# Mamba block, causal attention and top-2 mixture-of-experts feed-forward layers

A Trainium2 kernel in raw Bass, and a series of changes to it. Each change is traced through the code, then its result is given.

The kernel runs in phases: a Mamba block with routing, an expert phase, an attention phase with routing, and a combine phase that mixes expert outputs back into the rows. Each phase opens one block in which the engines run their own programs, unrolled in part and looped with `Fori` over pairs of rows or of expert turns. Many buffers in SBUF and PSUM are kept in two copies chosen by parity, and rows travel between phases through DRAM tensors such as `k.slots`, `k.results`, `k.x1` and `k.x3`. Order across engines comes from semaphores, most of them wrapped in `Count`: `need(eng, row, n)` waits for `(row + ahead) * per + n`, and `grant` adds `per * ahead` at the start so that early waits have something to pass on.

## The inputs

The reference program's inputs, by name, type and shape:

~~~text
L0_attn_a_x: float32 [16, 512, 256]
L0_attn_a_in_proj_w: float32 [256, 1024]
L0_attn_a_in_proj_b: float32 [1024]
L0_attn_a_conv_w: float32 [512, 1, 4]
L0_attn_a_conv_b: float32 [512]
L0_attn_a_x_proj_w: float32 [512, 544]
L0_attn_a_x_proj_b: float32 [544]
L0_attn_a_dt_proj_w: float32 [16, 512]
L0_attn_a_dt_proj_b: float32 [512]
L0_attn_a_D: float32 [512]
L0_attn_a_out_proj_w: float32 [512, 256]
L0_attn_a_out_proj_b: float32 [256]
L0_attn_b_w_q: float32 [256, 256]
L0_attn_b_w_k: float32 [256, 256]
L0_attn_b_w_v: float32 [256, 256]
L0_ffn_Wr: float32 [256, 8]
L0_ffn_W1: float32 [8, 256, 1024]
L0_ffn_b1: float32 [8, 1024]
L0_ffn_W2: float32 [8, 1024, 256]
L0_ffn_b2: float32 [8, 256]
~~~

## The kernel

This version passes the check below. Parts that the changes do not touch are left out, as marked.

~~~python
from contextlib import ExitStack
import numpy as np
import concourse.bass as bass
from concourse import mybir
ACT = mybir.ActivationFunctionType
ALU = mybir.AluOpType
AX = mybir.AxisListType
F32 = mybir.dt.float32
BF16 = mybir.dt.bfloat16
U32 = mybir.dt.uint32
P = 128
B, T, C = 16, 512, 256
NT, NC = T // P, C // P
DI, NS, DC = 512, 16, 4
ND = DI // P
E, H, K = 8, 1024, 2
NH = H // P
CAP = int(T / E * 1.25)
HALF = B // 2
ROWS = HALF * CAP
NR = ROWS // P
SLOTS = 2 * E * ROWS
EPS = 1e-5
FAR = float(2 * SLOTS)
RESET = 1.0e4
GN = 4
NG = NS // GN
SN = 2
STEPS = NS // SN * ND
XW = DI + 48
def need(eng, sem, value):
    if isinstance(value, int) and value <= 0:
        return
    eng.wait_ge(sem, value)
class Count:
    def __init__(self, sem, per, ahead=0):
        self.sem, self.per, self.ahead = sem, per, ahead
    def grant(self, eng):
        eng.sem_inc(self.sem, self.per * self.ahead)
    def need(self, eng, row, n):
        need(eng, self.sem, (row + self.ahead) * self.per + n)
class Chain(Count):
    def begin(self, eng, row):
# ... lines 44 to 127 left out
def route_best(dve, r, row):
# ... lines 129 to 132 left out
    s.settle()
    dve.sem_inc(r.held.sem, 1)
    for j in range(NT):
        s.add(dve.max(r.best[:, j, :], r.logits[:, j, :]))
    s.settle()
    dve.sem_inc(r.held.sem, 1)
    for j in range(NT):
        ins = dve.max_index(r.which[:, j, :], r.best[:, j, :], r.logits[:, j, :])
# ... lines 141 to 193 left out
def route_send(pool, r, row):
    r.done.need(pool, row, 1)
    pool.sem_inc(r.pool_held.sem, 1)
    for j in range(NT):
        for k in range(K):
# ... lines 199 to 205 left out
def build_kit(nc, ctx, w):
    k = Kit()
    def sb(name, shape, dt=F32):
        return ctx.enter_context(nc.sbuf_tensor(name, shape, dt))
    def sem(name):
        return ctx.enter_context(nc.semaphore(name))
# ... lines 212 to 220 left out
    def dram(name, shape):
        return nc.dram_tensor(name, shape, F32, kind="Internal").ap()
# ... lines 223 to 229 left out
        def _(pool):
            for t, v in ((k.ident, 0.0), (k.identb, 0.0), (k.earlier, 0.0), (k.ones, 1.0), (k.future, 0.0),
                         (k.minus_half, -0.5)):
                pool.memset(t[:], v).then_inc(made, 1)
            pool.memset(zero[:], 0.0).then_inc(zero_ready, 1)
            pool.wait_ge(made, 6)
            for t in (k.ident, k.identb):
                pool.affine_select(out=t[:], in_=t[:], compare_op=ALU.not_equal, fill=1.0, base=0,
                                   pattern=[[-1, P]], channel_multiplier=1).then_inc(shaped, 1)
            pool.affine_select(out=k.earlier[:], in_=k.earlier[:], compare_op=ALU.is_ge, fill=1.0, base=0,
                               pattern=[[-1, P]], channel_multiplier=1).then_inc(shaped, 1)
            pool.affine_select(out=k.future[:, T - P:], in_=k.future[:, T - P:], compare_op=ALU.is_ge, fill=-1.0e30, base=0,
                               pattern=[[-1, P]], channel_multiplier=1).then_inc(shaped, 1)
            pool.iota(k.iota_e[:], [[1, E]], base=0, channel_multiplier=0,
                      allow_small_or_imprecise_dtypes=True).then_inc(shaped, 1)
            pool.iota(k.row_base[:], [[E * ROWS, 2], [CAP, HALF]], base=0, channel_multiplier=0,
                      allow_small_or_imprecise_dtypes=True).then_inc(shaped, 1)
            pool.wait_ge(shaped, 6)
        @block.sync
        def _(sp):
            sp.dma_start(k.w_router[:], w["Wr"].rearrange("(k p) e -> p k e", p=P)).then_inc(loaded, 16)
            for e in range(E):
                sp.dma_start(k.b1[:, e, :], columns(w["b1"][e])).then_inc(loaded, 16)
            sp.wait_ge(zero_ready, 1)
            per = 4 * P
            for i in range(SLOTS // per):
                sp.dma_start(k.slots[i * per:(i + 1) * per].rearrange("(p r) c -> p (r c)", p=P),
                             zero[:]).then_inc(zeroed, 16)
            sp.wait_ge(loaded, 16 * (1 + E))
            sp.wait_ge(zeroed, 16 * (SLOTS // per))
    return k
def mamba_phase(nc, k, w):
    with ExitStack() as ctx:
        def sb(name, shape, dt=F32):
            return ctx.enter_context(nc.sbuf_tensor(name, shape, dt))
        def sem(name):
            return ctx.enter_context(nc.semaphore(name))
# ... lines 267 to 282 left out
        ys = ctx.enter_context(nc.psum_tensor("ys", [P, ND, T], F32))
        ring = ctx.enter_context(nc.psum_tensor("ring", [P, 2, T], F32))
        ob = ctx.enter_context(nc.psum_tensor("ob", [P, 2, T], F32))
# ... lines 286 to 293 left out
        TJ, IJ, SJ, UJ, DJ, JOBS = 0, NC, NC + ND, NC + ND + 1, NC + 2 * ND + 1, NC + 3 * ND + 1
        job_mm, job_ev = Count(sem("job_mm"), JOBS), Count(sem("job_ev"), JOBS)
        z_mm, z_ev = Count(sem("z_mm"), ND), Count(sem("z_ev"), ND)
        thz_ready, sz_ready = Count(sem("thz_ready"), ND), Count(sem("sz_ready"), ND)
# ... lines 298 to 305 left out
        CONSTS = 15
# ... lines 307 to 324 left out
        def load_x(sp, row):
            job_mm.need(sp, row - 1, NC)
            sp.dma_start(xt[:], w["x"][row].rearrange("(j p) c -> p j c", p=P)).then_inc(x_ld.sem, 16)
        def store_x1(sp, row):
            x1_ready.need(sp, row, 2)
            sp.dma_start(k.x1[row].rearrange("(j p) c -> p j c", p=P), x1[:]).then_inc(x1_st.sem, 16)
        def spread_b(sp, row, par):
            job_ev.need(sp, row, SJ + 1)
            sp.dma_start(k.b_rows[par], db[32:48, :]).then_inc(b_st.sem, 16)
            b_st.need(sp, row, 16)
# ... lines 335 to 354 left out
        def turned(act, row, c):
            job_mm.need(act, row, TJ + c + 1)
            z_mm.need(act, row - 1, ND)
            act.activation(xnT[:, c, :], ring[:, (TJ + c) % 2, :], ACT.Copy).then_inc(job_ev.sem, 1)
        def conv_input(act, row, m):
            job_mm.need(act, row, IJ + m + 1)
            dt_ready.need(act, row - 1, 1)
            act.activation(xc[:, m, DC - 1:], ring[:, (IJ + m) % 2, :], ACT.Identity,
                           bias=b_in[:, m:m + 1]).then_inc(job_ev.sem, 1)
        def tanh_x(act, row, m):
            conv.need(act, row, DC * (m + 1))
# ... lines 366 to 370 left out
        def delta_b(act, row):
            job_mm.need(act, row, SJ + 1)
            b_st.need(act, row - 1, 16)
            act.activation(db[:], ring[0:48, SJ % 2, :], ACT.Identity, bias=b_db[:]).then_inc(job_ev.sem, 1)
        def u_bias(act, row, par, m):
            job_mm.need(act, row, UJ + m + 1)
            y2_ready.need(act, row - 2, ND)
            act.activation(u[:, par, m, :], ring[:, (UJ + m) % 2, :], ACT.Identity,
                           bias=b_u[:, m:m + 1]).then_inc(job_ev.sem, 1)
        def step_size(act, row, m):
            job_mm.need(act, row, DJ + m + 1)
            act.activation(tail_of_xc[:, m, :], ring[:, (DJ + m) % 2, :], ACT.Abs).then_inc(job_ev.sem, 1)
        def log_part(act, row):
            job_ev.need(act, row, JOBS)
            act.activation(tail_of_xc, tail_of_xc, ACT.Exp, scale=-1.0).then_inc(exp_done.sem, 1)
            exp_done.need(act, row, 1)
# ... lines 387 to 404 left out
                ins = act.activation(da[:, s % 2, i, :], delta[:, par, dt, :], ACT.Exp,
                                     scale=-float(g * GN + part * SN + i + 1))
            ins.then_inc(da_ready.sem, 1)
        def conv_step(dve, row, m):
            if m == 0:
                conv.begin(dve, row)
            job_ev.need(dve, row, IJ + m + 1)
            job_mm.need(dve, row - 1, DJ)
            conv.add(dve.tensor_scalar(hx[:, m, :], xc[:, m, 0:T], w_conv[:, m, 0:1], b_conv[:, m:m + 1],
                                       ALU.mult, ALU.add))
            for t in range(1, DC):
                conv.settle()
                conv.add(dve.scalar_tensor_tensor(hx[:, m, :], xc[:, m, t:t + T], w_conv[:, m, t:t + 1], hx[:, m, :],
                                                  ALU.mult, ALU.add))
            if m == ND - 1:
                conv.end()
        def silu_x(dve, row, m):
            thx_ready.need(dve, row, m + 1)
            dve.scalar_tensor_tensor(hx[:, m, :], th[:, m % 2, :], 1.0, hx[:, m, :], ALU.add,
                                     ALU.mult).then_inc(xc_ready.sem, 1)
        def silu_z(dve, row, m):
            thz_ready.need(dve, row, m + 1)
            dve.scalar_tensor_tensor(sz[:, m, :], th[:, m % 2, :], 1.0, sz[:, m, :], ALU.add,
                                     ALU.mult).then_inc(sz_ready.sem, 1)
        def positive_part(dve, row, par, m):
            job_ev.need(dve, row, DJ + m + 1)
            da_ready.need(dve, row - 2, STEPS)
            dve.tensor_scalar(delta[:, par, m, :], ring[:, (DJ + m) % 2, :], 0.0, None,
                              ALU.max).then_inc(pos_ready.sem, 1)
        def step_sizes(dve, row, par):
            log_done.need(dve, row, 1)
            pos_ready.need(dve, row, ND)
            dve.tensor_tensor(delta[:, par], delta[:, par], tail_of_xc, ALU.add).then_inc(dt_ready.sem, 1)
            dt_ready.need(dve, row, 1)
            job_ev.need(dve, row, UJ + ND)
            dbu_ready.need(dve, row - 2, STEPS)
            dve.tensor_tensor(du[:, par], delta[:, par], u[:, par], ALU.mult).then_inc(dt_ready.sem, 1)
            dt_ready.need(dve, row, 2)
            dve.memset(delta[:, par, :, 0:1], RESET).then_inc(dt_ready.sem, 1)
        def scan_step(dve, row, s):
            da_ready.need(dve, row, s + 1)
            dbu_ready.need(dve, row, s + 1)
            summed.need(dve, row, s - 1)
            flat = [t[:, s % 2].rearrange("p n t -> p (n t)") for t in (hs, da, dbu)]
            dve.tensor_tensor_scan(flat[0], flat[1], flat[2], 0.0, ALU.mult, ALU.add).then_inc(scanned.sem, 1)
        def gate(dve, row, par, dt):
            summed.need(dve, row, STEPS - STEPS // NG + (GN // SN) * (dt + 1))
            o_mm.need(dve, row - 1, 2)
            dve.scalar_tensor_tensor(y2[:, dt, :], u[:, par, dt, :], d_skip[:, dt:dt + 1], ys[:, dt, :], ALU.mult,
                                     ALU.add).then_inc(ys_read.sem, 1)
            ys_read.need(dve, row, dt + 1)
# ... lines 456 to 465 left out
        def job_bank(pe, row, job):
            if job < 2:
                z_ev.need(pe, row - 1, ND - job)
            else:
                job_ev.need(pe, row, job - 1)
                if job >= DJ + 2:
                    pos_ready.need(pe, row, job - 1 - DJ)
            return ring[:, job % 2, :]
        def turn(pe, row, c):
            bank = job_bank(pe, row, TJ + c)
            norm.ready.need(pe, row, NT)
            for j in range(NT):
                mm = pe.transpose(bank[:, j * P:(j + 1) * P], xt[:, j, c * P:(c + 1) * P], k.ident[:])
            mm.then_inc(job_mm.sem, 1)
        def in_proj(pe, row, m):
            bank = job_bank(pe, row, IJ + m)
            job_ev.need(pe, row, IJ)
            for c in range(NC):
                mm = pe.matmul(bank, w_in[:, c, m * P:(m + 1) * P], xnT[:, c, :], start=(c == 0), stop=(c == NC - 1))
            mm.then_inc(job_mm.sem, 1)
        def z_proj(pe, row, m):
            if m < 2:
                job_ev.need(pe, row, JOBS - 1 + m)
                pos_ready.need(pe, row, ND - 1 + m)
            else:
# ... lines 491 to 495 left out
        def x_proj_small(pe, row):
            bank = job_bank(pe, row, SJ)
            xc_ready.need(pe, row, ND)
            for d in range(ND):
                mm = pe.matmul(bank[0:48, :], w_x[:, d, DI:], hx[:, d, :], start=(d == 0), stop=(d == ND - 1))
            mm.then_inc(job_mm.sem, 1)
        def x_proj(pe, row, m):
            bank = job_bank(pe, row, UJ + m)
            for d in range(ND):
                mm = pe.matmul(bank, w_x[:, d, m * P:(m + 1) * P], hx[:, d, :], start=(d == 0), stop=(d == ND - 1))
            mm.then_inc(job_mm.sem, 1)
        def dt_proj(pe, row, m):
            bank = job_bank(pe, row, DJ + m)
            job_ev.need(pe, row, SJ + 1)
            pe.matmul(bank, w_dt[:, m * P:(m + 1) * P], db[0:32, :], start=True, stop=True).then_inc(job_mm.sem, 1)
        def sum_step(pe, row, s):
            g, dt, part = step_of(s)
# ... lines 513 to 529 left out
        def rows(eng, one_row):
            one_row(0, 0)
            one_row(1, 1)
            with eng.Fori(1, B // 2 - 1) as pair:
                one_row(2 * pair, 0)
                one_row(2 * pair + 1, 1)
            one_row(B - 2, 0)
            one_row(B - 1, 1)
# ... lines 538 to 543 left out
            def _(sp):
                load_x(sp, 0)
                load_consts(sp)
                spread_b(sp, 0, 0)
                def one_row(row, par):
                    if not last(row):
                        load_x(sp, row + 1)
                    if not first(row):
                        store_x1(sp, row - 1)
                    if not last(row):
                        spread_b(sp, row + 1, 1 - par)
                rows(sp, one_row)
                store_x1(sp, B - 1)
                x1_st.need(sp, B - 1, 16)
            @block.gpsimd
            def _(pool):
                pool.memset(w_dt[:], 0.0).then_inc(dt_cleared, 1)
                pool.memset(b_db[:], 0.0).then_inc(bias_one, 1)
                pool.wait_ge(bias_one, 1)
                pool.affine_select(out=b_db[:], in_=b_db[:], compare_op=ALU.not_equal, fill=1.0, base=-NS,
                                   pattern=[[0, 1]], channel_multiplier=1).then_inc(bias_one, 1)
                pool.memset(w_x[:, :, DI + NS:DI + 32], 0.0).then_inc(cleared, 1)
                pool.memset(xc[:, :, 0:DC - 1], 0.0).then_inc(cleared, 1)
                pool.wait_ge(loaded, 16 * CONSTS)
                residual_and_bias(pool, 0, 0)
                norm_rstd(pool, norm, 0)
                def one_row(row, par):
                    for s in range(STEPS):
                        input_step(pool, row, par, s)
                        if s == 4 and not last(row):
                            residual_and_bias(pool, row + 1, 1 - par)
                        if s == 6 and not last(row):
                            norm_rstd(pool, norm, row + 1)
                        if s == 10 and not first(row):
                            norm_rstd(pool, r.norm, row - 1)
                        if s == 26 and not first(row):
                            route_send(pool, r, row - 1)
                rows(pool, one_row)
                norm_rstd(pool, r.norm, B - 1)
                route_send(pool, r, B - 1)
                r.sent.need(pool, B - 1, 16 * NT * K)
# ... lines 585 to 684 left out
            def _(pe):
                pe.wait_ge(loaded, 16 * CONSTS)
                pe.wait_ge(cleared, 1)
                def first_part(row, at=None):
                    for c in range(NC):
                        if at in (None, 8):
                            turn(pe, row, c)
                    for m in range(ND):
                        if at in (None, 9 + m):
                            in_proj(pe, row, m)
                    if at in (None, 16):
                        x_proj_small(pe, row)
                    for m in range(ND):
                        if at in (None, 17 + m):
                            x_proj(pe, row, m)
                    for m in range(ND):
                        if at in (None, 21 + m // 2):
                            dt_proj(pe, row, m)
                first_part(0)
                def one_row(row, par):
                    for s in range(STEPS):
                        sum_step(pe, row, s)
                        if 3 <= s < 3 + ND:
                            z_proj(pe, row, s - 3)
                        if s == 2 and not first(row):
                            out_proj(pe, row - 1)
                        if not last(row):
                            first_part(row + 1, s)
                        if not first(row):
                            if s == 13:
                                for c in range(NC):
                                    route_transpose(pe, r, row - 1, c)
                            if s == 15:
                                route_logits(pe, r, row - 1)
                            if s == 19:
                                route_places(pe, r, row - 1)
                rows(pe, one_row)
                out_proj(pe, B - 1)
                for c in range(NC):
                    route_transpose(pe, r, B - 1, c)
                route_logits(pe, r, B - 1)
                route_places(pe, r, B - 1)
def experts_phase(nc, k, w, name):
    with ExitStack() as ctx:
        def sb(n, shape, dt=F32):
            return ctx.enter_context(nc.sbuf_tensor(f"{name}_{n}", shape, dt))
        def sem(n):
            return ctx.enter_context(nc.semaphore(f"{name}_{n}"))
        w1, w2 = sb("w1", [P, 2, NC, H]), sb("w2", [P, 2, NH, C])
        b1, b2 = sb("b1", [P, 2, NH]), sb("b2", [P, 2, C])
        rows, rowsT = sb("rows", [P, 2, NR, C]), sb("rowsT", [P, NC, ROWS])
        hT, y = sb("hT", [P, NH, ROWS]), sb("y", [P, 2, NR, C])
        tbank = ctx.enter_context(nc.psum_tensor(name + "_tbank", [P, 2, 512], F32))
        hbank = ctx.enter_context(nc.psum_tensor(name + "_hbank", [P, 4, 512], F32))
        ybank = ctx.enter_context(nc.psum_tensor(name + "_ybank", [P, 2, 512], F32))
        TURNS = 2 * E
        HN = 2
        HW = ROWS // HN
        TJ = 3
        loaded = [Count(sem(f"loaded{i}"), 64) for i in range(2)]
        stored, y_free = Count(sem("stored"), 16), Count(sem("y_free"), 1, ahead=2)
        b1_ready = Count(sem("b1_ready"), 1)
        t_mm, t_ev = Count(sem("t_mm"), TJ), Count(sem("t_ev"), TJ, ahead=1)
        h_mm, h_ev = Count(sem("h_mm"), NH * HN), Count(sem("h_ev"), NH * HN, ahead=1)
        y_mm, y_ev = Count(sem("y_mm"), NR, ahead=2), Count(sem("y_ev"), NR, ahead=2)
        def load(sp, turn, pair, par, e):
            y_mm.need(sp, turn - 2, NR)
            y_ev.need(sp, turn - 2, NR)
            for dst, src in ((rows[:, par], k.slots[bass.ds(turn * ROWS, ROWS)].rearrange("(r p) c -> p r c", p=P)),
                             (w1[:, par], w["W1"][e].rearrange("(k p) h -> p k h", p=P)),
                             (w2[:, par], w["W2"][e].rearrange("(m p) c -> p m c", p=P)),
                             (b2[:, par], w["b2"][e].partition_broadcast(P))):
                sp.dma_start(dst, src).then_inc(loaded[par].sem, 16)
        def turn_rows(pe, turn, pair, par):
            loaded[par].need(pe, pair, 64)
            for job in range(TJ):
                if job < 2:
                    t_ev.need(pe, turn - 1, TJ - job)
                    for r in range(4):
                        mm = pe.transpose(tbank[:, job, r * P:(r + 1) * P], rows[:, par, r, job * P:(job + 1) * P],
                                          k.ident[:])
                else:
                    t_ev.need(pe, turn, 1)
                    for c in range(NC):
                        mm = pe.transpose(tbank[:, 0, c * P:(c + 1) * P], rows[:, par, 4, c * P:(c + 1) * P], k.ident[:])
                mm.then_inc(t_mm.sem, 1)
        def turned(dve, turn):
            for job in range(TJ):
                t_mm.need(dve, turn, job + 1)
                if job < 2:
# ... lines 775 to 780 left out
                for n in range(HN):
                    job = m * HN + n
                    if job == 0:
                        t_ev.need(pe, turn, TJ)
                    h_ev.need(pe, turn, job - 3)
                    for c in range(NC):
                        mm = pe.matmul(hbank[:, job % 4, 0:HW], w1[:, par, c, m * P:(m + 1) * P],
                                       rowsT[:, c, n * HW:(n + 1) * HW], start=(c == 0), stop=(c == NC - 1))
                    mm.then_inc(h_mm.sem, 1)
        def relu(act, turn, par):
            for m in range(NH):
                for n in range(HN):
                    job = m * HN + n
                    h_mm.need(act, turn, job + 1)
                    act.activation(hT[:, m, n * HW:(n + 1) * HW], hbank[:, job % 4, 0:HW], ACT.Relu,
                                   bias=b1[:, par, m:m + 1]).then_inc(h_ev.sem, 1)
        def second_product(pe, turn, par):
            for r in range(NR):
                if r == 0:
                    h_ev.need(pe, turn, NH * HN)
                y_ev.need(pe, turn, r - 1)
                for m in range(NH):
                    mm = pe.matmul(ybank[:, (par + r) % 2, 0:C], hT[:, m, r * P:(r + 1) * P], w2[:, par, m, :],
                                   start=(m == 0), stop=(m == NH - 1))
                mm.then_inc(y_mm.sem, 1)
        def second_bias(dve, turn, par):
            y_free.need(dve, turn - 2, 1)
            for r in range(NR):
                y_mm.need(dve, turn, r + 1)
                dve.tensor_tensor(y[:, par, r, :], ybank[:, (par + r) % 2, 0:C], b2[:, par, :],
                                  ALU.add).then_inc(y_ev.sem, 1)
        def store(pool, turn, par):
            y_ev.need(pool, turn, NR)
            pool.dma_start(k.results[bass.ds(turn * ROWS, ROWS)].rearrange("(r p) c -> p r c", p=P),
                           y[:, par]).then_inc(stored.sem, 16)
            stored.need(pool, turn, 16)
            pool.sem_inc(y_free.sem, 1)
        with nc.Block() as block:
            @block.sync
            def _(sp):
                with sp.Fori(0, 2) as half:
                    with sp.Fori(0, E // 2) as e2:
                        for par in range(2):
                            load(sp, half * E + e2 * 2 + par, half * (E // 2) + e2, par, e2 * 2 + par)
            @block.tensor
            def _(pe):
                y_mm.grant(pe)
                turn_rows(pe, 0, 0, 0)
                def pair_of_turns(pair, last=False):
                    for par in range(2):
                        turn = pair * 2 + par
                        first_product(pe, turn, par)
                        if not (last and par == 1):
                            turn_rows(pe, turn + 1, pair + par, 1 - par)
                        second_product(pe, turn, par)
                with pe.Fori(0, TURNS // 2 - 1) as pair:
                    pair_of_turns(pair)
                pair_of_turns(TURNS // 2 - 1, last=True)
            @block.scalar
            def _(act):
                h_ev.grant(act)
                with act.Fori(0, 2) as half:
                    with act.Fori(0, E // 2) as e2:
                        for par in range(2):
                            turn = half * E + e2 * 2 + par
                            act.activation(b1[:, par, :], k.b1[:, bass.ds(e2 * 2 + par, 1), :].rearrange("p a m -> p (a m)"),
                                           ACT.Copy).then_inc(b1_ready.sem, 1)
                            b1_ready.need(act, turn, 1)
                            relu(act, turn, par)
            @block.vector
            def _(dve):
                t_ev.grant(dve)
                y_ev.grant(dve)
                turned(dve, 0)
                def pair_of_turns(pair, last=False):
                    for par in range(2):
                        turn = pair * 2 + par
                        if not (last and par == 1):
                            turned(dve, turn + 1)
                        second_bias(dve, turn, par)
                with dve.Fori(0, TURNS // 2 - 1) as pair:
                    pair_of_turns(pair)
                pair_of_turns(TURNS // 2 - 1, last=True)
            @block.gpsimd
            def _(pool):
                y_free.grant(pool)
                with pool.Fori(0, TURNS // 2) as pair:
                    for par in range(2):
                        store(pool, pair * 2 + par, par)
                stored.need(pool, TURNS - 1, 16)
class Mixer:
    def __init__(self, sb, sem, name, k, copies, ahead):
        self.k, self.copies = k, copies
        self.index = sb(name + "_index", [P, copies, NT * K], U32)
        self.got, self.share = sb(name + "_got", [P, copies, NT * K, C]), sb(name + "_share", [P, NT * K])
        self.index_ready = Count(sem(name + "_index_ready"), 1)
        self.pool_held = sem(name + "_pool_held")
        self.fetched = [Count(sem(f"{name}_fetched{i}"), 16 * NT * K) for i in range(copies)]
        self.steps = Chain(sem(name + "_steps"), 1 + NT * K, ahead)
def mix_fetch(pool, x, row, nth, copy):
    x.steps.need(pool, row - x.copies, 1 + NT * K)
    pool.tensor_copy(x.index[:, copy, :], x.k.fetch[:, bass.ds(row, 1), :].rearrange("p a s -> p (a s)")) \
        .then_inc(x.index_ready.sem, 1)
    x.index_ready.need(pool, row, 1)
    pool.sem_inc(x.pool_held, 1)
    for s in range(NT * K):
        pool.indirect_dma_start(x.got[:, copy, s, :], None, x.k.results,
                                bass.IndirectOffsetOnAxis(ap=x.index[:, copy, s:s + 1], axis=0),
                                bounds_check=SLOTS - 1, oob_is_err=False).then_inc(x.fetched[copy].sem, 16)
def mix(dve, x, row, nth, copy, base, out):
    s = x.steps
    s.begin(dve, row)
    s.add(dve.tensor_copy(x.share[:], x.k.share[:, bass.ds(row, 1), :].rearrange("p a s -> p (a s)")))
    s.settle()
    x.fetched[copy].need(dve, nth, 16 * NT * K)
# ... lines 896 to 902 left out
def attention_phase(nc, k, w):
    with ExitStack() as ctx:
        def sb(name, shape, dt=F32):
            return ctx.enter_context(nc.sbuf_tensor("a_" + name, shape, dt))
        def sem(name):
            return ctx.enter_context(nc.semaphore("a_" + name))
        GAMMA = 1.0 / float(np.sqrt(np.float32(C)))
# ... lines 910 to 917 left out
        ring = ctx.enter_context(nc.psum_tensor("a_ring", [P, 2, T], F32))
        sbank = ctx.enter_context(nc.psum_tensor("a_sbank", [P, 2, T], F32))
        tbank = ctx.enter_context(nc.psum_tensor("a_tbank", [P, 2, T], F32))
        obank = ctx.enter_context(nc.psum_tensor("a_obank", [P, 2, T], F32))
        r = Router(sb, sem, k, [ring[:, 0, :], ring[:, 1, :]], ring[:, 0, :], ring[:, 1, :])
        mixer = Mixer(sb, sem, "mix", k, 1, 0)
        norm = Norm(sb, sem, k, "norm")
        loaded = sem("loaded")
        x_ld, x3_st = Count(sem("x_ld"), 16), Count(sem("x3_st"), 16)
        t_mm, t_ev = Count(sem("t_mm"), NC), Count(sem("t_ev"), NC)
        QKV = 6
        qkv_mm, qkv_ev = Count(sem("qkv_mm"), QKV), Count(sem("qkv_ev"), QKV)
        s_mm, max_ready, exp_ready = Count(sem("s_mm"), NT), Chain(sem("max_ready"), 2 * NT), Count(sem("exp_ready"), NT)
        p_mm, p_ev = Count(sem("p_mm"), NT), Count(sem("p_ev"), NT)
        o_mm, inv_ready, x3_ready = Count(sem("o_mm"), NT), Count(sem("inv_ready"), NT), Count(sem("x3_ready"), NT)
        def load_x(sp, row):
            mixer.steps.need(sp, row - 1, 1 + NT * K)
            sp.dma_start(xa[:], k.x1[row].rearrange("(j p) c -> p j c", p=P)).then_inc(x_ld.sem, 16)
        def store_x3(sp, row):
            x3_ready.need(sp, row, NT)
            sp.dma_start(k.x3[row].rearrange("(j p) c -> p j c", p=P), x3[:]).then_inc(x3_st.sem, 16)
        def add_ffn(dve, row, par):
            x_ld.need(dve, row, 16)
            mix(dve, mixer, row, row, 0, xa, x2[:, par])
        def row_max(dve, row, i):
            if i == 0:
# ... lines 944 to 951 left out
        def add_attention(dve, row, par, i):
# ... lines 953 to 957 left out
            dve.scalar_tensor_tensor(x3[:, i, :], obank[:, i % 2, 0:C], inverse[:, i:i + 1], x2[:, par, i, :],
                                     ALU.mult, ALU.add).then_inc(x3_ready.sem, 1)
        def qkv_copy(act, row, job):
            qkv_mm.need(act, row, job + 1)
# ... lines 962 to 967 left out
        def probs(act, row, i):
# ... lines 969 to 971 left out
            else:
                p_mm.need(act, row, i - 1)
            x3_ready.need(act, row - 1, NT)
            act.activation(pr[:, i % 2, 0:(i + 1) * P], sbank[:, i % 2, 0:(i + 1) * P], ACT.Exp, bias=bias[:, i:i + 1],
                           scale=GAMMA, accum_out=total[:, i:i + 1]).then_inc(exp_ready.sem, 1)
# ... lines 977 to 1025 left out
        def values(pe, row, i):
# ... lines 1027 to 1029 left out
            if i < 2:
                x3_ready.need(pe, row - 1, i + 3)
            else:
                x3_ready.need(pe, row, i - 1)
            for j in range(i + 1):
                mm = pe.matmul(obank[:, i % 2, 0:C], prT[:, i % 2, j * P:(j + 1) * P], v[:, j, :], start=(j == 0),
                               stop=(j == i))
            mm.then_inc(o_mm.sem, 1)
        def rows(eng, one_row):
            one_row(0, 0)
            one_row(1, 1)
            with eng.Fori(1, B // 2 - 1) as pair:
                one_row(2 * pair, 0)
                one_row(2 * pair + 1, 1)
            one_row(B - 2, 0)
            one_row(B - 1, 1)
        def is_row(row, n):
            return isinstance(row, int) and row == n
        with nc.Block() as block:
            @block.sync
            def _(sp):
                load_x(sp, 0)
                for t, n in ((wq, "w_q"), (wk, "w_k"), (wv, "w_v")):
                    sp.dma_start(t[:], w[n].rearrange("(k p) n -> p k n", p=P)).then_inc(loaded, 16)
                load_x(sp, 1)
                def one_row(row, par):
                    if not is_row(row, 0):
                        store_x3(sp, row - 1)
                    if not (is_row(row, B - 2) or is_row(row, B - 1)):
                        load_x(sp, row + 2)
                rows(sp, one_row)
                store_x3(sp, B - 1)
                x3_st.need(sp, B - 1, 16)
            @block.gpsimd
            def _(pool):
                mix_fetch(pool, mixer, 0, 0, 0)
                norm_rstd(pool, norm, 0)
                mix_fetch(pool, mixer, 1, 1, 0)
                def one_row(row, par):
                    if not is_row(row, 0):
                        norm_rstd(pool, r.norm, row - 1)
                    if not is_row(row, B - 1):
                        norm_rstd(pool, norm, row + 1)
                    if not (is_row(row, B - 2) or is_row(row, B - 1)):
                        mix_fetch(pool, mixer, row + 2, row + 2, 0)
                    if not is_row(row, 0):
                        route_send(pool, r, row - 1)
                rows(pool, one_row)
                norm_rstd(pool, r.norm, B - 1)
                route_send(pool, r, B - 1)
                r.sent.need(pool, B - 1, 16 * NT * K)
            @block.scalar
            def _(act):
                for c in range(NC):
                    turned(act, 0, c)
                def one_row(row, par):
                    for job in range(QKV):
                        qkv_copy(act, row, job)
                    if not is_row(row, 0):
                        for c in range(NC):
                            route_turned(act, r, row - 1, c)
                    probs(act, row, 0)
                    if not is_row(row, B - 1):
                        for c in range(NC):
                            turned(act, row + 1, c)
                    probs(act, row, 1)
                    probs(act, row, 2)
                    if not is_row(row, 0):
                        route_exp(act, r, row - 1)
                    probs(act, row, 3)
                rows(act, one_row)
                for c in range(NC):
                    route_turned(act, r, B - 1, c)
                route_exp(act, r, B - 1)
            @block.vector
            def _(dve):
                add_ffn(dve, 0, 0)
                norm_stats(dve, norm, x2[:, 0], 0)
                norm_apply(dve, norm, x2[:, 0], xn, 0)
                def one_row(row, par):
                    if not is_row(row, 0):
                        x3_ready.need(dve, row - 1, NT)
                        norm_stats(dve, r.norm, x3, row - 1)
                    if not is_row(row, B - 1):
                        add_ffn(dve, row + 1, 1 - par)
                    if not is_row(row, 0):
                        route_norm(dve, r, x3, row - 1)
                    if not is_row(row, B - 1):
                        norm_stats(dve, norm, x2[:, 1 - par], row + 1)
                    row_max(dve, row, 0)
                    row_max(dve, row, 1)
                    if not is_row(row, B - 1):
                        t_mm.need(dve, row, NC)
                        norm_apply(dve, norm, x2[:, 1 - par], xn, row + 1)
                    probs_turned(dve, row, 0)
                    if not is_row(row, 0):
                        route_best(dve, r, row - 1)
                    add_attention(dve, row, par, 0)
                    row_max(dve, row, 2)
                    probs_turned(dve, row, 1)
                    add_attention(dve, row, par, 1)
                    row_max(dve, row, 3)
                    max_ready.end()
                    probs_turned(dve, row, 2)
                    add_attention(dve, row, par, 2)
                    if not is_row(row, 0):
                        route_slots(dve, r, row - 1)
                    probs_turned(dve, row, 3)
                    add_attention(dve, row, par, 3)
                rows(dve, one_row)
                x3_ready.need(dve, B - 1, NT)
                norm_stats(dve, r.norm, x3, B - 1)
                route_norm(dve, r, x3, B - 1)
                route_best(dve, r, B - 1)
                route_slots(dve, r, B - 1)
            @block.tensor
            def _(pe):
                for c in range(NC):
                    turn(pe, 0, c)
                pe.wait_ge(loaded, 48)
                def one_row(row, par):
                    for job in range(QKV):
                        qkv(pe, row, job)
                    scores(pe, row, 0)
                    scores(pe, row, 1)
                    if not is_row(row, 0):
                        for c in range(NC):
                            qkv_ev.need(pe, row, 2 * NC + c + 1)
                            route_transpose(pe, r, row - 1, c)
                    if not is_row(row, B - 1):
                        for c in range(NC):
                            turn(pe, row + 1, c)
                    turn_probs(pe, row, 0)
                    if not is_row(row, 0):
                        if not is_row(row, B - 1):
                            t_ev.need(pe, row + 1, 1)
                        route_logits(pe, r, row - 1)
                    values(pe, row, 0)
                    scores(pe, row, 2)
                    turn_probs(pe, row, 1)
                    values(pe, row, 1)
                    scores(pe, row, 3)
                    turn_probs(pe, row, 2)
                    values(pe, row, 2)
                    if not is_row(row, 0):
                        if not is_row(row, B - 1):
                            t_ev.need(pe, row + 1, 2)
                        route_places(pe, r, row - 1)
                    turn_probs(pe, row, 3)
                    values(pe, row, 3)
                rows(pe, one_row)
                for c in range(NC):
                    route_transpose(pe, r, B - 1, c)
                route_logits(pe, r, B - 1)
                route_places(pe, r, B - 1)
def combine_phase(nc, k, out):
    with ExitStack() as ctx:
        def sb(name, shape, dt=F32):
            return ctx.enter_context(nc.sbuf_tensor("c_" + name, shape, dt))
        def sem(name):
            return ctx.enter_context(nc.semaphore("c_" + name))
        xa, xo = sb("xa", [P, 2, NT, C]), sb("xo", [P, 2, NT, C])
        mixer = Mixer(sb, sem, "mix", k, 2, 2)
        x_ld = [Count(sem(f"x_ld{i}"), 16) for i in range(2)]
        stored = [Count(sem(f"stored{i}"), 16, ahead=1) for i in range(2)]
        with nc.Block() as block:
            @block.sync
            def _(sp):
                with sp.Fori(0, B // 2) as pair:
                    for par in range(2):
                        row = 2 * pair + par
                        mixer.steps.need(sp, row - 2, 1 + NT * K)
                        sp.dma_start(xa[:, par], k.x3[bass.ds(row, 1)].rearrange("a (j p) c -> p (a j) c", p=P)) \
                            .then_inc(x_ld[par].sem, 16)
            @block.gpsimd
            def _(pool):
                with pool.Fori(0, B // 2) as pair:
                    for par in range(2):
                        mix_fetch(pool, mixer, 2 * pair + par, pair, par)
            @block.vector
            def _(dve):
                mixer.steps.grant(dve)
                with dve.Fori(0, B // 2) as pair:
                    for par in range(2):
                        x_ld[par].need(dve, pair, 16)
                        stored[par].need(dve, pair - 1, 16)
                        mix(dve, mixer, 2 * pair + par, pair, par, xa[:, par], xo[:, par])
            @block.scalar
            def _(act):
                for par in range(2):
                    stored[par].grant(act)
                with act.Fori(0, B // 2) as pair:
                    for par in range(2):
                        row = 2 * pair + par
                        mixer.steps.need(act, row, 1 + NT * K)
                        act.dma_start(out[bass.ds(row, 1)].rearrange("a (j p) c -> p (a j) c", p=P), xo[:, par]) \
                            .then_inc(stored[par].sem, 16)
                for par in range(2):
                    stored[par].need(act, B // 2 - 1, 16)
SHORT = {"L0_attn_a_": "", "L0_attn_b_": "", "L0_ffn_": ""}
def short(name):
    for head in SHORT:
        if name.startswith(head):
            return name[len(head):]
    return name
def build(nc, arrays):
    w = {}
    for name, a in arrays.items():
        w[short(name)] = nc.dram_tensor(name, a.shape, mybir.dt.from_np(a.dtype), kind="ExternalInput").ap()
    out = nc.dram_tensor("out", (B, T, C), F32, kind="ExternalOutput").ap()
    with ExitStack() as ctx:
        ctx.enter_context(nc.allow_non_contiguous_dma(reason="short bias vectors, once"))
        k = build_kit(nc, ctx, w)
        mamba_phase(nc, k, w)
        experts_phase(nc, k, w, "ffn1")
        attention_phase(nc, k, w)
# ... lines 1246 to 1256 left out
~~~

## The check

Each version is built for the chip and then run in the instruction-level simulator with its race detector on. The run must end, and the outputs must be finite and agree with the reference within bounds. A version can fail by a data race (a PSUM bank conflict among them), a semaphore race, a deadlock, NaN or inf, wrong values, a read of memory that it has not written, or a refusal by the build. The simulator fills memory that was never written with NaN and refuses most reads of bytes that still belong to an earlier tile.

## Change 1, to the kernel above

~~~diff
--- before.py
+++ after.py
@@ -742,11 +742,11 @@
         HW = ROWS // HN
         TJ = 3
         loaded = [Count(sem(f"loaded{i}"), 64) for i in range(2)]
-        stored, y_free = Count(sem("stored"), 16), Count(sem("y_free"), 1, ahead=2)
+        stored = [Count(sem(f"stored{i}"), 16) for i in range(2)]
         b1_ready = Count(sem("b1_ready"), 1)
         t_mm, t_ev = Count(sem("t_mm"), TJ), Count(sem("t_ev"), TJ, ahead=1)
         h_mm, h_ev = Count(sem("h_mm"), NH * HN), Count(sem("h_ev"), NH * HN, ahead=1)
-        y_mm, y_ev = Count(sem("y_mm"), NR, ahead=2), Count(sem("y_ev"), NR, ahead=2)
+        y_mm, y_ev = Count(sem("y_mm"), NR, ahead=1), Count(sem("y_ev"), NR, ahead=1)
         def load(sp, turn, pair, par, e):
             y_mm.need(sp, turn - 2, NR)
             y_ev.need(sp, turn - 2, NR)
@@ -803,8 +803,8 @@
                     mm = pe.matmul(ybank[:, (par + r) % 2, 0:C], hT[:, m, r * P:(r + 1) * P], w2[:, par, m, :],
                                    start=(m == 0), stop=(m == NH - 1))
                 mm.then_inc(y_mm.sem, 1)
-        def second_bias(dve, turn, par):
-            y_free.need(dve, turn - 2, 1)
+        def second_bias(dve, turn, pair, par):
+            stored[par].need(dve, pair - 1, 16)
             for r in range(NR):
                 y_mm.need(dve, turn, r + 1)
                 dve.tensor_tensor(y[:, par, r, :], ybank[:, (par + r) % 2, 0:C], b2[:, par, :],
@@ -812,9 +812,7 @@
         def store(pool, turn, par):
             y_ev.need(pool, turn, NR)
             pool.dma_start(k.results[bass.ds(turn * ROWS, ROWS)].rearrange("(r p) c -> p r c", p=P),
-                           y[:, par]).then_inc(stored.sem, 16)
-            stored.need(pool, turn, 16)
-            pool.sem_inc(y_free.sem, 1)
+                           y[:, par]).then_inc(stored[par].sem, 16)
         with nc.Block() as block:
             @block.sync
             def _(sp):
@@ -857,17 +855,17 @@
                         turn = pair * 2 + par
                         if not (last and par == 1):
                             turned(dve, turn + 1)
-                        second_bias(dve, turn, par)
+                        second_bias(dve, turn, pair, par)
                 with dve.Fori(0, TURNS // 2 - 1) as pair:
                     pair_of_turns(pair)
                 pair_of_turns(TURNS // 2 - 1, last=True)
             @block.gpsimd
             def _(pool):
-                y_free.grant(pool)
                 with pool.Fori(0, TURNS // 2) as pair:
                     for par in range(2):
                         store(pool, pair * 2 + par, par)
-                stored.need(pool, TURNS - 1, 16)
+                for par in range(2):
+                    stored[par].need(pool, TURNS // 2 - 1, 16)
 class Mixer:
     def __init__(self, sb, sem, name, k, copies, ahead):
         self.k, self.copies = k, copies
@@ -1189,9 +1187,9 @@
         def sem(name):
             return ctx.enter_context(nc.semaphore("c_" + name))
         xa, xo = sb("xa", [P, 2, NT, C]), sb("xo", [P, 2, NT, C])
-        mixer = Mixer(sb, sem, "mix", k, 2, 2)
+        mixer = Mixer(sb, sem, "mix", k, 2, 1)
         x_ld = [Count(sem(f"x_ld{i}"), 16) for i in range(2)]
-        stored = [Count(sem(f"stored{i}"), 16, ahead=1) for i in range(2)]
+        stored = [Count(sem(f"stored{i}"), 16) for i in range(2)]
         with nc.Block() as block:
             @block.sync
             def _(sp):
@@ -1216,8 +1214,6 @@
                         mix(dve, mixer, 2 * pair + par, pair, par, xa[:, par], xo[:, par])
             @block.scalar
             def _(act):
-                for par in range(2):
-                    stored[par].grant(act)
                 with act.Fori(0, B // 2) as pair:
                     for par in range(2):
                         row = 2 * pair + par
~~~

The change gives `experts_phase` one `stored` semaphore per parity in place of `stored` and `y_free`, lowers the `ahead` of `y_mm`, `y_ev` and the combine mixer to 1, and drops the combine `stored` grants. Two things are to be checked: whether every rebased wait is nonnegative and reachable from the first turn or row, and whether `y[:, par]` is rewritten only after its previous store has landed.

`NR` is 5 and `TURNS` is 16. `grant` adds `per * ahead`, so `y_mm` and `y_ev` start at 5. `load` asks both for 5·turn: 0, then 5 from the grant, then 10, which takes turn 0's five products and five adds. `second_product` asks `y_ev` for 5·turn + r + 4, which is 4 at its lowest. The combine mixer counts 9 per row above a grant of 9: the sync engine and `mix_fetch` ask 9·row, the scalar engine 9·row + 18. Combine's `stored[par]` is asked for 16·pair, and 128 at the close, for eight stores of 16. No value is negative, and earlier work supplies each one.

`second_bias` asks `stored[par]` for 16·pair. `store` issues the DMA after `y_ev.need(pool, turn, NR)`, so after that turn's `second_bias`, which had itself waited for every earlier store of its parity. One store per semaphore is in flight, so 16·pair means all of them have landed before `y[:, par]` is rewritten. Each closing wait asks 128, again eight stores.

Verdict: it passes the check.

Result: the version passed the check.

## Change 2, on top of change 1

~~~diff
--- before.py
+++ after.py
@@ -1106,7 +1106,6 @@
                 norm_apply(dve, norm, x2[:, 0], xn, 0)
                 def one_row(row, par):
                     if not is_row(row, 0):
-                        x3_ready.need(dve, row - 1, NT)
                         norm_stats(dve, r.norm, x3, row - 1)
                     if not is_row(row, B - 1):
                         add_ffn(dve, row + 1, 1 - par)
~~~

The change removes the vector engine's wait on `x3_ready` for row `row - 1` at the head of `one_row` in `attention_phase`. Two things are to be checked: whether `norm_stats` reads `x3` only after the preceding row's last `add_attention` write is complete, and whether `x3` keeps that row's values until `norm_stats` and `route_norm` have both read them.

`one_row(0, 0)` ends with `add_attention(dve, row, par, 3)`, which writes `x3[:, 3, :]` and raises `x3_ready` to 4. `one_row(1, 1)` now opens with `norm_stats(dve, r.norm, x3, row - 1)`. The deleted wait asked for 0·4 + 4 = 4. Other waits for 4 sit on the sync engine in `store_x3`, the scalar engine in `probs` and the tensor engine in `values` at i = 1. The last two lead to row 1's own products, which the vector engine consumes after `norm_stats`.

Nothing thus orders the write of slice 3 before its read. Both are vector ops, but the Trainium skill's page "VectorE: DVE Perf Modes" says program order with its DRAIN is no data-visibility fence. The same page saw the stale read vanish with one op in between, so the detector asks for more than the measured hazard. The first read of row 0's slice 3 is a race on `x3`.

The second place is untouched: `add_attention(dve, row, par, 0)`, the next writer of `x3`, still stands after `norm_stats` and `route_norm`, and it waits for `o_mm` from `values`, which the tensor engine issues after `route_transpose` has waited for `route_norm`.

Verdict: it fails with a data race.

Result: the version failed with a data race.

~~~text
RaceCondition: Single-core race (core 0)
READ(a_x3) without proper synchronization with prior op WRITE(a_x3) which is DVE instruction #2229, but this READ is only synchronized with DVE instructions through #2228.
Prior Instruction I-8447 : DVE TensorScalarPtr wait:S[a_o_mm]>=4 out=[dt.float32@a_x3_set+768:[[1024, 128], [1, 256]]] in=[dt.float32@a_obank_set+512:[[1024, 128], [1, 256]], dt.float32@a_inverse_set+3:[[4, 128], [1, 1]], dt.float32@a_x2_set+768:[[2048, 128], [1, 256]]] op0=AluOpType.mult reverse0=False op1=AluOpType.add reverse1=False apply_transpose=False is_tensor_scalar_addr=False is_scalar_tensor_tensor=True is_tensor_tensor_scan=False negate_second_output=False  update:S[a_x3_ready]++1
[cut]
~~~

## Change 3, to the kernel above

~~~diff
--- before.py
+++ after.py
@@ -1216,8 +1216,6 @@
                         mix(dve, mixer, 2 * pair + par, pair, par, xa[:, par], xo[:, par])
             @block.scalar
             def _(act):
-                for par in range(2):
-                    stored[par].grant(act)
                 with act.Fori(0, B // 2) as pair:
                     for par in range(2):
                         row = 2 * pair + par
~~~

The change removes the two `stored[par].grant(act)` calls from the scalar block of `combine_phase` and leaves both `stored` counts declared with `ahead=1`. Two things are to be checked: whether `stored[par]` can reach the value that the vector engine waits for at pair 0 before `mix`, and whether the stores alone bring `stored[par]` to the value of the scalar engine's closing wait.

With `ahead=1`, `stored[par].need(dve, pair - 1, 16)` asks for 16·pair + 16, which is 16 at pair 0. The removed grants gave each semaphore that 16. What remains is the store's own `.then_inc(stored[par].sem, 16)`, on the scalar engine.

The scalar engine issues row 0's store after `mixer.steps.need(act, row, 1 + NT * K)`. The mixer has `per` 9 and `ahead` 2, so this asks for 27. `mixer.steps.grant(dve)` supplies 18, and the other 9 come from `mix` for row 0. On the vector engine that `mix` stands behind the wait for `stored[0]` at 16. The vector engine waits for a store, the scalar engine waits for the mix, and the counts stay at 0 and 18. The sync engine and gpsimd stop at row 2, which also asks for 27.

The closing wait holds a second fault. `stored[par].need(act, B // 2 - 1, 16)` asks for 8·16 + 16 = 144, and eight stores give 128. The circle at pair 0 is met first, because no store is issued.

Verdict: it deadlocks.

Result: the version deadlocked.

~~~text
DeadlockException: Deadlock detected!
simulate(): machine quiescent with 5 timeline(s) still parked — deadlock:
  Core 0: DVE waits for ACT, ACT waits for DVE.
  The program has branches, so an instruction said to be still to come may never run.
  Core 0: DVE is stuck at I-11836 (FusedRegOps, just before kernel.py:893): c_stored0 (Sem223) is 0 and must be >= 16. ACT I-11583 (DMACopy, kernel.py:1223) would add 16, but comes 1 instruction after I-11842, where ACT is stuck.
  Core 0: ACT is stuck at I-11842 (FusedRegOps, just before kernel.py:1223): c_mix_steps (Sem220) is 18 and must be >= 27. DVE I-11493 (TensorCopy, kernel.py:893) would add 1, but comes 1 instruction after I-11836, where DVE is stuck; 17 more instructions would add to it.
[cut]
~~~
